# A change to a kernel

A Trainium2 kernel in Tile for eight cores. Each change is traced through the code before it is run; then its result is given, and at the end why.

## The inputs

From the reference program:

~~~python
kernel_name = 'mk_perceiver_d1_seqx_r4_397151'
~~~

The reference program's inputs, by name, type and shape, before any split over the cores:

~~~text
x: bfloat16 [1, 128, 512]
ctx_512: bfloat16 [1, 12544, 128]
L0_xattn_Wq: bfloat16 [512, 512]
L0_xattn_Wkv_expand: bfloat16 [1024, 128]
L0_xattn_Wout: bfloat16 [512, 512]
L0_attn_Wq: bfloat16 [512, 512]
L0_attn_Wk: bfloat16 [512, 512]
L0_attn_Wv: bfloat16 [512, 512]
L0_attn_Wo: bfloat16 [512, 512]
L0_ffn_wg_router: bfloat16 [32, 512]
L0_ffn_w_gate: bfloat16 [32, 512, 352]
L0_ffn_w_up: bfloat16 [32, 512, 352]
L0_ffn_w_down: bfloat16 [32, 352, 512]
L0_ffn_ws_gate: bfloat16 [512, 704]
L0_ffn_ws_up: bfloat16 [512, 704]
L0_ffn_ws_down: bfloat16 [704, 512]
~~~

## The kernel

This version passes the check below.

~~~python
import struct
import concourse.bass as bass
from concourse import mybir
BF = mybir.dt.bfloat16
F32 = mybir.dt.float32
AF = mybir.ActivationFunctionType
ALU = mybir.AluOpType
AX = mybir.AxisListType
CORES = ("core_a", "core_b", "hbm")
GROUPS = [list(range(8))]
EPS = 1e-5
ISD = 32.0 ** -0.5
F = 352
FSH = 88
CAP = 48
HALF = 256
def bf16(v):
    i = struct.unpack("I", struct.pack("f", v))[0]
    i += 0x7FFF + ((i >> 16) & 1)
    return struct.unpack("f", struct.pack("I", i & 0xFFFF0000))[0]
def input_shard_spec():
    return {
        "L0_xattn_Wq": (CORES, None),
        "L0_xattn_Wout": (None, CORES),
        "L0_attn_Wq": (CORES, None),
        "L0_attn_Wk": (CORES, None),
        "L0_attn_Wv": (CORES, None),
        "L0_attn_Wo": (None, CORES),
        "L0_ffn_w_gate": (CORES, None, None),
        "L0_ffn_w_up": (CORES, None, None),
        "L0_ffn_w_down": (CORES, None, None),
        "L0_ffn_ws_gate": (None, CORES),
        "L0_ffn_ws_up": (None, CORES),
        "L0_ffn_ws_down": (CORES, None),
    }
def kernel(tc, ins, outs):
    with tc.manual_schedule(), tc.sbuf_pool(name="w", bufs=1) as wp, tc.sbuf_pool(name="sb", bufs=1) as sb, \
            tc.psum_pool(name="py", bufs=1) as py:
        Kernel(tc, ins, outs[0], wp, sb, py).run()
def bcast(ap, shape):
    return ap.to_broadcast(shape)
class Kernel:
    def __init__(self, tc, ins, out, wp, sb, py):
        self.tc, self.nc, self.out, self.wp, self.sb, self.py = tc, tc.nc, out, wp, sb, py
        self.ins = {k: v[tuple(slice(None) for _ in v.shape)] for k, v in ins.items()}
        self.V, self.S, self.T, self.G = tc.nc.vector, tc.nc.scalar, tc.nc.tensor, tc.nc.gpsimd
    def after(self, inst, on):
        self.tc.add_manual_dep(inst.ins, on.ins.name, mybir.DependencyInfo(mybir.DependencyClass.Sync, mybir.DependencyReason.DATA), reason="pacing")
    def t(self, shape, name, dt=BF):
        return self.sb.tile(shape, dt, name=name)
    def exchange(self, name, src, pattern, kind="repeat", sizes=None):
        dst, sem = self.shared[name]
        inc = self.cc.remote_dma_broadcast_einops(dst[:], src, remote_sem=sem, sizes=sizes, **{kind: pattern})
        self.cc.wait_inc(sem, inc, acquire=[dst[:]])
        return dst
    def fill(self, n, at=None):
        o = self.ya[:, 0:128] if at is None else at
        for _ in range(n):
            self.T.matmul(o, lhsT=self.ones[:], rhs=self.ones[:], start=True, stop=True)
    def bank(self, i, shape, dt=F32):
        return self.py.tile(shape, dt, tag=f"B{i}", bufs=1, name=f"B{i}")
    def dma(self, dst, src):
        return self.nc.sync.dma_start(out=dst, in_=src)
    def load_small(self):
        nc, wp, ins = self.nc, self.wp, self.ins
        self.S.preload_act_table_set("natural_log_exp_and_others")
        w = lambda shape, name, dt=BF: wp.tile(shape, dt, name=name)
        self.xs = w([128, 512], "xs")
        self.dma(self.xs[:], ins["x"][0])
        pid = nc.scalar.partition_id()
        self.wkv = w([128, 128], "wkv")
        wkv_src = ins["L0_xattn_Wkv_expand"].rearrange("(t r) l -> t r l", t=2)
        nc.scalar.dma_start(out=self.wkv[:], in_=wkv_src[:, bass.ds(pid * 64, 64), :])
        self.wq1 = w([64, 512], "wq1")
        self.dma(self.wq1[:], ins["L0_xattn_Wq"])
        self.ctx = w([128, 128], "ctx")
        self.dma(self.ctx[:], ins["ctx_512"][0, 0:128, :])
        self.wo1 = w([128, 4, 64], "wo1")
        self.wo2 = w([128, 4, 64], "wo2")
        self.dma(self.wo2[:], ins["L0_attn_Wo"].rearrange("(j p) c -> p j c", p=128))
        self.bulk("g0")
        self.wqk2 = w([128, 512], "wqk2")
        self.dma(self.wqk2[0:64, :], ins["L0_attn_Wq"])
        self.dma(self.wqk2[64:128, :], ins["L0_attn_Wk"])
        self.bulk("u0")
        self.wv2 = w([64, 512], "wv2")
        self.dma(self.wv2[:], ins["L0_attn_Wv"])
        self.wr = w([32, 512], "wr")
        self.dma(self.wr[:], ins["L0_ffn_wg_router"])
        self.bulk("sd b0")
    def plan_bulk(self):
        wp, ins = self.wp, self.ins
        self.wg = [wp.tile([128, 4, F], BF, name=f"wg{e}") for e in range(4)]
        self.wu = [wp.tile([128, 4, F], BF, name=f"wu{e}") for e in range(4)]
        self.wsg = wp.tile([128, 4, 2, FSH], BF, name="wsg")
        self.wd = wp.tile([128, 4, 3, 512], BF, name="wd")
        self.wsd = wp.tile([FSH, 512], BF, name="wsd")
        q = {}
        for e in range(4):
            q[f"g{e}"] = (self.wg[e][:], ins["L0_ffn_w_gate"][e].rearrange("(j p) f -> p j f", p=128))
            q[f"u{e}"] = (self.wu[e][:], ins["L0_ffn_w_up"][e].rearrange("(j p) f -> p j f", p=128))
        q["sg"] = (self.wsg[:, :, 0, :], ins["L0_ffn_ws_gate"].rearrange("(j p) f -> p j f", p=128))
        q["su"] = (self.wsg[:, :, 1, :], ins["L0_ffn_ws_up"].rearrange("(j p) f -> p j f", p=128))
        wdv = ins["L0_ffn_w_down"]
        for k in range(4):
            q[f"a{k}"] = (self.wd[:, k, 0:2, :], wdv[k, 0:256, :].rearrange("(c p) d -> p c d", p=128))
            q[f"b{k}"] = (self.wd[32:128, k, 2, :], wdv[k, 256:F, :])
        q["sd"] = (self.wsd[:], ins["L0_ffn_ws_down"])
        self.bulk_q = q
    def bulk(self, names, on=None):
        for n in names.split():
            d = self.dma(*self.bulk_q[n])
            if on is not None:
                self.after(d, on)
    def consts(self):
        V, G, wp = self.V, self.G, self.wp
        G.dma_start(out=self.wo1[:], in_=self.ins["L0_xattn_Wout"].rearrange("(j p) c -> p j c", p=128))
        c = {}
        for n in ("ident", "ones", "mean_w", "mask", "maskT", "tri", "ident8", "zero", "nmean_w", "rank"):
            c[n] = wp.tile([128, 128], BF, name=n)
            setattr(self, n, c[n])
        self.epsc = wp.tile([128, 1], F32, name="epsc")
        V.memset(self.ones[:], 1.0)
        V.memset(self.zero[:], 0.0)
        V.memset(self.mean_w[:], 1.0 / 512)
        V.memset(self.nmean_w[:], -1.0 / 512)
        V.memset(self.epsc[:], EPS)
        self.big = wp.tile([128, 2], BF, name="big")
        V.memset(self.big[:], 1.0e36)
        self.slot = wp.tile([128, CAP], F32, name="slot")
        def sel(out, in_, sign, op, fillv):
            G.affine_select(out=out[:], in_=in_[:], pattern=[[-sign, 128]], compare_op=op, fill=fillv, base=0, channel_multiplier=sign)
        sel(self.ident, self.ones, 1, ALU.is_equal, 0.0)
        sel(self.mask, self.zero, 1, ALU.is_ge, -1e30)
        sel(self.maskT, self.zero, -1, ALU.is_ge, -1e30)
        sel(self.tri, self.ones, -1, ALU.is_gt, 0.0)
        V.tensor_scalar(out=self.ident8[:], in0=self.ident[:], scalar1=0.125, scalar2=None, op0=ALU.mult)
        G.iota(self.slot[:], pattern=[[1, CAP]], base=-64, channel_multiplier=0, allow_small_or_imprecise_dtypes=True)
        self.epsw, rest = wp.tile([128, 128], BF, name="epsw"), EPS
        G.memset(self.epsw[:], 0.0)
        for p in (0, 32, 64):
            G.memset(self.epsw[p:p + 1, :], bf16(rest))
            rest -= bf16(rest)
        G.memset(self.wd[0:32, :, 2, :], 0.0)
        self.ht = [self.t([128, 3, 64], f"ht{e}") for e in range(4)]
        self.pw = self.t([128, 4, 64], "pw")
        for h in self.ht:
            G.memset(h[:, :, CAP:64], 0.0)
        G.memset(self.pw[:, :, CAP:64], 0.0)
    def pre_scores(self, banks, first=0):
        if first == 0:
            self.scores = []
        for i, b in enumerate(banks, first):
            p = self.bank(b, [128, 128])
            self.scores.append(p)
            self.T.matmul(p[:], lhsT=self.ident[:], rhs=(self.mask, self.maskT)[i // 2][:], start=True, stop=False)
    def attention(self, q, k, v, name, banks, fills):
        T, V, S = self.T, self.V, self.S
        Sp, STp = self.scores[:2], self.scores[2:]
        hs = lambda ap, h: ap[32 * h:32 * h + 32, :]
        for h in range(2):
            T.matmul(Sp[h][:], lhsT=hs(q, h), rhs=hs(k, h), start=False, stop=True)
        for h in range(2):
            T.matmul(STp[h][:], lhsT=hs(k, h), rhs=hs(q, h), start=False, stop=False)
        fills[0]()
        nmx = [self.t([128, 1], f"nmx{name}{h}") for h in range(2)]
        pt = [self.t([128, 128], f"pt{name}{h}") for h in range(2)]
        sums, junk = self.t([128, 2], f"sums{name}", F32), self.t([128, 128], f"junk{name}")
        with self.nc.allow_low_precision("the max is rounded to bf16, the same in both layouts"):
            for h in range(2):
                V.tensor_reduce(out=nmx[h][:], in_=Sp[h][:], axis=AX.X, op=ALU.max, negate=True)
        fills[1]()
        for h in range(2):
            T.matmul(STp[h][:], lhsT=nmx[h][:].to_broadcast([128, 128]), rhs=self.ident[:], start=False, stop=True)
        for h in range(2):
            S.activation(out=junk[:], in_=Sp[h][:], func=AF.Exp, bias=nmx[h][:], accum_out=sums[:, h:h + 1])
        for h in range(2):
            S.activation(out=pt[h][:], in_=STp[h][:], func=AF.Exp)
        fills[2]()
        rb = self.t([128, 2], f"rb{name}")
        with self.nc.allow_low_precision("an operand of the matmul below"):
            V.reciprocal(out=rb[:], in_=sums[:])
        lb, z = [self.bank(i, [128, 64]) for i in banks]
        for i in (0, 2, 1, 3):
            qh, h = i // 2, i % 2
            T.matmul(lb[32 * i:32 * i + 32, :], lhsT=rb[:, h:h + 1].to_broadcast([128, 32]), rhs=self.ident[:, 64 * qh:64 * qh + 64],
                     start=True, stop=True, tile_position=(0, 32 * i))
        rl = self.t([128, 64], f"rl{name}", F32)
        V.tensor_copy(out=rl[:], in_=lb[:])
        for i in (0, 2, 1, 3):
            qh, h = i // 2, i % 2
            T.matmul(z[32 * i:32 * i + 32, :], lhsT=v[:, 32 * h:32 * h + 32], rhs=pt[h][:, 64 * qh:64 * qh + 64],
                     start=True, stop=True, tile_position=(0, 32 * i))
        zt = self.t([128, 64], f"zt{name}")
        self.z_inst = V.tensor_tensor(out=zt[:], in0=z[:], in1=rl[:], op=ALU.mult)
        return zt
    def turn_out(self, wo, bank, sps, name):
        T = self.T
        tps = self.bank(bank, [128, 4, 128], BF)
        for j in range(4):
            T.matmul(sps, lhsT=wo[:, j, :], rhs=self.nmean_w[:, 0:1], start=(j == 0), stop=(j == 3))
        for j in range(4):
            for d in range(2):
                T.transpose(tps[64 * d:64 * d + 64, j, :], wo[:, j, :], self.ident[:], tile_position=(0, 64 * d))
        nm = self.t([64, 1], f"nm{name}", F32)
        self.V.tensor_copy(out=nm[:], in_=sps)
        return tps, nm
    def center_out(self, tps, nm, cen):
        self.S.activation(out=cen[:, 0:512], in_=tps[0:64].rearrange("p a b -> p (a b)"), func=AF.Identity, bias=nm[:])
    def gather_out(self, cen, name):
        return self.exchange(f"w{name}", cen[:], "R (a b) f -> S (R b) a f", sizes={"a": 4, "b": 16})
    def raw_out(self, tps, name):
        raw = self.t([128, 512], f"wraw{name}")
        self.S.copy(out=raw[:], in_=tps[:].rearrange("p a b -> p (a b)"))
        return raw
    def gather_z(self, z, name):
        return self.exchange(f"z{name}", z[:], "R (x b) f -> S (R b) x f", sizes={"x": 8, "b": 16})
    def pre_residual(self, banks, lhs, rhs):
        self.xr = [self.bank(i, [128, 128]) for i in banks]
        for j, o in enumerate(self.xr):
            self.T.matmul(o[:], lhsT=lhs(j), rhs=rhs(j), start=True, stop=False)
    def residual(self, wfull, zall, name, after=()):
        T, V, S = self.T, self.V, self.S
        xt = [self.t([128, 128], f"xt{name}{j}") for j in range(4)]
        sq = [self.t([128, 128], f"sq{name}{j}") for j in range(4)]
        for j, o in enumerate(self.xr):
            for a in range(4):
                T.matmul(o[:].rearrange("p (q f) -> p q f", q=2), lhsT=wfull[:, a, 128 * j:128 * j + 128],
                         rhs=zall[:].rearrange("p (q a) f -> p q a f", q=2)[:, :, a, :], start=False, stop=(a == 3))
            for f in dict(after).get(j, ()):
                f()
            if j % 2 == 0:
                V.tensor_copy(xt[j][:], o[:])
                V.tensor_tensor(out=sq[j][:], in0=xt[j][:], in1=xt[j][:], op=ALU.mult)
            elif j == 3:
                S.activation(out=sq[j][:], in_=o[:], func=AF.Square)
                S.copy(out=xt[j][:], in_=o[:])
            else:
                S.copy(out=xt[j][:], in_=o[:])
                S.activation(out=sq[j][:], in_=o[:], func=AF.Square)
        return xt, sq
    def rstds(self, what, dt=F32, eps=False):
        S = self.S
        lns = [self.t(shape, f"ln{name}", F32) for _, shape, name in what]
        rs = [self.t(shape, f"r{name}", dt) for _, shape, name in what]
        for (vps, shape, _), ln in zip(what, lns):
            S.activation(out=ln[:], in_=vps, func=AF.Ln, bias=self.epsc[0:shape[0], :] if eps else 0.0, scale=1.0)
        for ln, r in zip(lns, rs):
            S.activation(out=r[:], in_=ln[:], func=AF.Exp, scale=-0.5)
        return rs
    def rstd(self, vps, shape, name, dt=F32, eps=False):
        return self.rstds(((vps, shape, name),), dt, eps)[0]
    def run(self):
        sb = self.sb
        self.plan_bulk()
        self.load_small()
        self.consts()
        self.b7 = self.bank(7, [128, 512])
        self.ya = self.b7[:, 0:256]
        shapes = {"w1": [128, 4, 512], "z1": [128, 8, 64], "w2": [128, 4, 544], "z2": [128, 8, 64],
                  "ya": [128, 8, HALF // 8], "yb": [128, 8, 64 - HALF // 8],
                  "fa": [128, 8, HALF // 8], "fb": [128, 8, 64 - HALF // 8]}
        tiles = {n: self.t(shape, f"x_{n}") for n, shape in shapes.items()}
        with self.tc.collective(replica_groups=GROUPS, shared_outs=[t[:] for t in tiles.values()], sems=len(tiles)) as cc:
            self.cc = cc
            self.shared = {n: (tiles[n], sem) for n, sem in zip(tiles, cc.sems)}
            x2t, sq2 = self.attention_layers()
            self.experts(x2t, sq2)
    def attention_layers(self):
        T, V, S, G = self.T, self.V, self.S, self.G
        xs, ident = self.xs, self.ident
        wo1, wo2 = self.wo1, self.wo2
        self.fill(13)
        self.pre_scores((5, 6, 3, 4))
        st, mv = self.t([128, 6], "st", F32), self.t([128, 2], "mv", F32)
        V.bn_stats(out=st[:], in_=xs[:])
        V.bn_aggr(out=mv[:], in_=st[:])
        xps = self.bank(0, [128, 4, 128], BF)
        for j in range(4):
            T.transpose(xps[:, j, :], xs[:, 128 * j:128 * j + 128], ident[:])
        tps = self.bank(1, [128, 4, 64], BF)
        for j in range(4):
            T.transpose(tps[:, j, :], self.wq1[:, 128 * j:128 * j + 128], ident[0:64, 0:64])
        cps = self.bank(2, [128, 128], BF)
        T.transpose(cps[:], self.ctx[:], ident[:])
        self.fill(4)
        xt0, wq1t = self.t([128, 4, 128], "xt0"), self.t([128, 4, 64], "wq1t")
        ctxt, wkvt = self.t([128, 128], "ctxt"), self.t([128, 128], "wkvt")
        S.activation(out=wq1t[:], in_=tps[:], func=AF.Copy, scale=ISD)
        for i in (0, 2):
            V.tensor_copy(out=xt0[:, i:i + 2, :], in_=xps[:, i:i + 2, :])
        r1 = self.rstd(mv[:, 1:2], [128, 1], "1", BF, True)
        V.tensor_copy(out=ctxt[:], in_=cps[:])
        m512 = self.t([128, 1], "m512", F32)
        V.tensor_scalar(out=m512[:], in0=mv[:, 0:1], scalar1=512.0, scalar2=None, op0=ALU.mult)
        wsum = self.b7[:, 320:384]
        for j in range(4):
            T.matmul(wsum, lhsT=self.nmean_w[:], rhs=wq1t[:, j, :], start=(j == 0), stop=(j == 3))
        wkps = self.bank(0, [128, 128], BF)
        T.transpose(wkps[:], self.wkv[:], ident[:])
        mw = self.t([128, 64], "mw")
        V.tensor_scalar(out=mw[:], in0=wsum, scalar1=m512[:], scalar2=None, op0=ALU.mult)
        S.copy(out=wkvt[:], in_=wkps[:])
        qps, rps = self.bank(1, [64, 128]), self.bank(2, [64, 128])
        T.matmul(rps[:], lhsT=r1[:].to_broadcast([128, 64]), rhs=ident[:], start=True, stop=True)
        for j in range(4):
            T.matmul(qps[:], lhsT=wq1t[:, j, :], rhs=xt0[:, j, :], start=(j == 0), stop=False)
        T.matmul(qps[:], lhsT=mw[:], rhs=ident[:], start=False, stop=True)
        kps, vps = self.bank(0, [64, 128]), self.b7[:, 386:450]
        T.matmul(kps[:], lhsT=wkvt[:, 0:64], rhs=ctxt[:], start=True, stop=True)
        k1, v1, q1 = self.t([64, 128], "k1"), self.t([128, 64], "v1"), self.t([64, 128], "q1")
        rb1 = self.t([64, 128], "rb1", F32)
        V.tensor_copy(out=rb1[:], in_=rps[:])
        S.copy(out=k1[:], in_=kps[:])
        V.tensor_tensor(out=q1[:], in0=qps[:], in1=rb1[:], op=ALU.mult)
        out1 = self.turn_out(wo1, 2, self.b7[0:64, 384:385], "1")
        wfull, wraw = [], []
        xc = self.t([128, 512], "xc")
        def mid():
            cen = self.t([64, 512], "wcen1")
            self.center_out(*out1, cen)
            wfull.append(self.gather_out(cen, "1"))
            T.matmul(vps, lhsT=ctxt[:], rhs=wkvt[:, 64:128], start=True, stop=True)
            self.fill(6)
        def centre():
            V.tensor_copy(out=v1[:], in_=vps)
            for i in range(2):
                V.tensor_scalar(out=xc[:, 256 * i:256 * i + 256], in0=xs[:, 256 * i:256 * i + 256], scalar1=mv[:, 0:1], scalar2=None, op0=ALU.subtract)
        wrj, nmr, wrc = self.t([32, 512], "wrj"), self.t([32, 1], "nmr", F32), self.t([32, 512], "wrc")
        def routers():
            self.fill(4)
            S.activation(out=wrj[:], in_=self.wr[:], func=AF.Identity, scale=-1.0 / 512, accum_out=nmr[:])
            wraw.append(self.raw_out(out1[0], "1"))
        z1 = self.attention(q1[:], k1[:], v1, "1", (0, 1), (mid, centre, routers))
        wraw1, = wraw
        zi1 = self.z_inst
        zall1 = self.gather_z(z1, "1")
        out2 = self.turn_out(wo2, 5, self.b7[0:64, 385:386], "2")
        tps = self.bank(4, [128, 4, 128], BF)
        for j in range(4):
            T.transpose(tps[:, j, :], self.wqk2[:, 128 * j:128 * j + 128], ident[:])
        wqkt, wvt, wrt = self.t([128, 4, 128], "wqkt"), self.t([128, 4, 64], "wvt"), self.t([128, 4, 32], "wrt")
        V.tensor_scalar(out=wrc[:], in0=self.wr[:], scalar1=nmr[:], scalar2=None, op0=ALU.add)
        V.tensor_scalar(out=wqkt[:, :, 0:64], in0=tps[:, :, 0:64], scalar1=ISD, scalar2=None, op0=ALU.mult)
        cen2 = self.t([64, 544], "wcen2")
        self.center_out(*out2, cen2)
        wraw2 = self.raw_out(out2[0], "2")
        tps2 = self.bank(3, [128, 4, 64], BF)
        for j in range(4):
            T.transpose(tps2[:, j, :], self.wv2[:, 128 * j:128 * j + 128], ident[0:64, 0:64])
        rps = self.b7[:, 128:256].rearrange("p (a b) -> p a b", b=32)
        for j in range(4):
            T.matmul(rps[:, j, :], lhsT=wrc[:, 128 * j:128 * j + 128], rhs=ident[0:32, 0:32], start=True, stop=True)
        V.tensor_copy(out=wrt[:], in_=rps)
        V.tensor_copy(out=wqkt[:, :, 64:128], in_=tps[:, :, 64:128])
        V.tensor_copy(out=wvt[:], in_=tps2[:])
        wfull2 = []
        def logit_weights():
            mps = self.b7[0:64, 256:288]
            for j in range(4):
                T.matmul(mps, lhsT=wo2[:, j, :], rhs=wrt[:, j, :], start=(j == 0), stop=(j == 3))
            V.tensor_copy(out=cen2[:, 512:544], in_=mps)
            wfull2.append(self.gather_out(cen2, "2"))
        self.pre_residual((0, 2, 6, 1), lambda j: xc[:, 128 * j:128 * j + 128], lambda j: ident[:])
        self.bulk("g1 sg u1 g2 su b1", on=zi1)
        x1t, sq1 = self.residual(wfull[0], zall1, "1")
        qkps, rbps, rcps = self.bank(4, [64, 2, 128]), self.bank(3, [64, 128]), self.bank(2, [128, 1])
        def qk(i, js):
            for j in js:
                T.matmul(qkps[:, i, :], lhsT=wqkt[:, j, 64 * i:64 * i + 64], rhs=x1t[j][:], start=(j == 0), stop=(j == 3))
        def var(js):
            for j in js:
                T.matmul(rbps[:], lhsT=self.mean_w[:, 0:64], rhs=sq1[j][:], start=False, stop=(j == 3))
        qk(0, range(2))
        T.matmul(rbps[:], lhsT=self.ones[:, 0:64], rhs=self.epsw[:], start=True, stop=False)
        var(range(2))
        qk(0, (2,))
        var((2, 3))
        qk(0, (3,))
        qk(1, range(4))
        T.matmul(rcps[:], lhsT=self.epsw[:], rhs=self.ones[:, 0:1], start=True, stop=False)
        for j in range(4):
            T.matmul(rcps[:], lhsT=sq1[j][:], rhs=self.mean_w[:, 0:1], start=False, stop=(j == 3))
        rb2, rc1 = self.rstd(rbps[:], [64, 128], "b2"), self.rstd(rcps[:], [128, 1], "c1")
        logit_weights()
        v2ps = self.bank(0, [128, 64])
        for j in range(4):
            T.matmul(v2ps[:], lhsT=x1t[j][:], rhs=wvt[:, j, :], start=(j == 0), stop=(j == 3))
        self.pre_scores((6, 1, 5, 3))
        self.fill(3)
        qk2 = self.t([64, 2, 128], "qk2")
        V.tensor_tensor(out=qk2[:], in0=qkps[:], in1=rb2[:].unsqueeze(1).to_broadcast([64, 2, 128]), op=ALU.mult)
        v2 = self.t([128, 64], "v2")
        V.tensor_scalar(out=v2[:], in0=v2ps[:], scalar1=rc1[:], scalar2=None, op0=ALU.mult)
        z2 = self.attention(qk2[:, 0, :], qk2[:, 1, :], v2, "2", (2, 0), (lambda: self.fill(10), lambda: None, lambda: self.fill(4)))
        self.bulk("u2 g3 u3 a0 a1 a2 a3 b2 b3", on=self.z_inst)
        zall2 = self.gather_z(z2, "2")
        V.scalar_tensor_tensor(out=self.rank[:], in0=self.ident[:], scalar=-64.0, in1=self.tri[:], op0=ALU.mult, op1=ALU.add)
        self.vpid = self.nc.vector.partition_id()
        self.pre_residual((6, 1, 5, 3), lambda j: ident[:], lambda j: x1t[j][:])
        self.ya, self.yb = self.b7[:, 0:HALF], self.bank(4, [128, 512 - HALF])
        halves = self.halves = ((self.ya, 0, HALF), (self.yb, HALF, 512))
        for y, n0, n1 in halves:
            T.matmul(y[:], lhsT=self.ident8[:], rhs=xs[:, n0:n1], start=True, stop=False)
        for z, wraw in ((z1, wraw1), (z2, wraw2)):
            for y, n0, n1 in halves:
                for d in range(2):
                    s = slice(64 * d, 64 * d + 64)
                    T.matmul(y[s, :], lhsT=z[s, :], rhs=wraw[s, n0:n1], start=False, stop=False, tile_position=(64 * d, 64 * d))
        self.lps, self.vps = self.bank(0, [128, 34]), self.bank(2, [128, 1])
        T.matmul(self.lps[:, 32:34], lhsT=self.ones[:], rhs=self.big[:], start=True, stop=True)
        T.matmul(self.vps[:], lhsT=self.epsw[:], rhs=self.ones[:, 0:1], start=True, stop=False)
        for j in range(4):
            T.matmul(self.lps[:, 0:32], lhsT=x1t[j][:], rhs=wrt[:, j, :], start=(j == 0), stop=False)
        w2 = wfull2[0]
        def logits():
            for a in range(4):
                for q in range(2):
                    T.matmul(self.lps[64 * q:64 * q + 64, 0:32], lhsT=zall2[:, 4 * q + a, :], rhs=w2[:, a, 512:544],
                             start=False, stop=(a == 3), tile_position=(0, 64 * q))
        return self.residual(w2, zall2, "2", ((3, (logits,)),))
    def experts(self, x2t, sq2):
        T, V, S, t, ident = self.T, self.V, self.S, self.t, self.ident
        halves = self.halves
        lps, sps, vps = self.lps, self.bank(6, [128, 2 * FSH]), self.vps
        shared = lambda j: T.matmul(sps[:], lhsT=x2t[j][:], rhs=self.wsg[:, j].rearrange("p a b -> p (a b)"), start=(j == 0), stop=(j == 3))
        xps = [self.bank(b, [128, 2, 128], BF) for b in (1, 3)]
        turn = lambda j: T.transpose(xps[j // 2][:, j % 2, :], x2t[j][:], ident[:])
        turn(0)
        turn(1)
        for j in range(4):
            T.matmul(vps[:], lhsT=sq2[j][:], rhs=self.mean_w[:, 0:1], start=False, stop=(j == 3))
        turn(2)
        turn(3)
        for j in range(3):
            shared(j)
        cps = self.bank(5, [128, 32])
        m8 = t([128, 8], "m8", F32)
        V.max(out=m8[:], in_=lps[:])
        mr = t([128, 32], "mr", F32)
        V.match_replace(out=mr[:], in_to_replace=m8[:], in_values=lps[:, 0:32], imm_value=-3.0e38)
        sel = t([128, 32], "sel")
        V.tensor_tensor(out=sel[:], in0=mr[:], in1=lps[:, 0:32], op=ALU.not_equal)
        T.matmul(cps[:], lhsT=self.rank[:], rhs=sel[:], start=True, stop=True)
        shared(3)
        rc2 = self.rstd(vps[:], [128, 1], "c2")
        lg = t([128, 32], "lg", F32)
        V.tensor_copy(lg[:], lps[:, 0:32])
        x2n = [t([128, 256], f"x2n{i}") for i in range(2)]
        S.activation(out=x2n[0][:], in_=xps[0][:].rearrange("p a b -> p (a b)"), func=AF.Copy, scale=rc2[:])
        V.tensor_scalar(out=x2n[1][:], in0=xps[1][:].rearrange("p a b -> p (a b)"), scalar1=rc2[:], scalar2=None, op0=ALU.mult)
        pm, pms = [], []
        for e0, n in ((0, 1), (1, 1), (2, 2)):
            m = t([128, n, CAP], f"pm{e0}")
            V.tensor_tensor(out=m[:], in0=self.slot[:].unsqueeze(1).to_broadcast([128, n, CAP]),
                            in1=cps[:, bass.ds(self.vpid * 4 + e0, n)].unsqueeze(2).to_broadcast([128, n, CAP]), op=ALU.is_equal)
            pm += [m[:, i, :] for i in range(n)]
            pms.append((e0, n, m))
            if e0 == 0:
                nb = t([128, 1], "nb", F32)
                V.tensor_scalar(out=nb[:], in0=m8[:, 2:3], scalar1=rc2[:], scalar2=-1.0, op0=ALU.mult, op1=ALU.mult)
                ex, sall = t([128, 32], "ex", F32), t([128, 1], "sall", F32)
                S.activation(out=ex[:], in_=lg[:], func=AF.Exp, bias=nb[:], scale=rc2[:], accum_out=sall[:])
        def gather(e, banks):
            xe = []
            for i, b in enumerate(banks):
                n = 4 // len(banks)
                o, x = self.bank(b, [128, n, CAP]), t([128, n, CAP], f"xe{e}{i}")
                for j in range(n):
                    k = n * i + j
                    T.matmul(o[:, j, :], lhsT=x2n[k // 2][:, 128 * (k % 2):128 * (k % 2) + 128], rhs=pm[e], start=True, stop=True)
                (S.copy if i else V.tensor_copy)(out=x[:], in_=o[:])
                xe += [x[:, j, :] for j in range(n)]
            return xe
        def gate_up(e, xe, bank):
            o = self.bank(bank, [128, 2, 3, CAP])
            for i, w in enumerate((self.wg[e], self.wu[e])):
                for c, f0 in enumerate((0, 128, F - 128)):
                    for j in range(4):
                        T.matmul(o[:, i, c, :], lhsT=w[:, j, f0:f0 + 128], rhs=xe[j], start=(j == 0), stop=(j == 3))
            return o
        def act(e, o):
            sg = t([128, 3, CAP], f"sg{e}", F32)
            S.activation(out=sg[:], in_=o[:, 0], func=AF.Silu)
            V.tensor_tensor(out=self.ht[e][:, :, 0:CAP], in0=o[:, 1], in1=sg[:], op=ALU.mult)
        xe = [gather(0, (1, 3)), gather(1, (0,))]
        es, stop6 = t([128, 32], "es", F32), t([128, 1], "stop6", F32)
        V.scalar_tensor_tensor(out=es[:], in0=ex[:], scalar=1.0, in1=sel[:], op0=ALU.mult, op1=ALU.mult, accum_out=stop6[:])
        den, rden = t([128, 1], "den", F32), t([128, 1], "rden", F32)
        V.scalar_tensor_tensor(out=den[:], in0=sall[:], scalar=1e-20, in1=stop6[:], op0=ALU.mult, op1=ALU.add)
        V.reciprocal(out=rden[:], in_=den[:])
        wsel = t([128, 4], "wsel", F32)
        V.tensor_scalar(out=wsel[:], in0=es[:, bass.ds(self.vpid * 4, 4)], scalar1=rden[:], scalar2=None, op0=ALU.mult)
        for e0, n, m in pms:
            self.G.tensor_tensor(out=self.pw[:, e0:e0 + n, 0:CAP], in0=m[:], in1=wsel[:, e0:e0 + n].unsqueeze(2).to_broadcast([128, n, CAP]), op=ALU.mult)
        xe.append(gather(2, (2,)))
        o0 = gate_up(0, xe[0], 5)
        xe.append(gather(3, (1,)))
        s_sh, h_sh = t([128, FSH], "s_sh", F32), t([128, FSH], "h_sh")
        S.activation(out=s_sh[:], in_=sps[:, 0:FSH], func=AF.Silu, scale=rc2[:])
        V.scalar_tensor_tensor(out=h_sh[:], in0=sps[:, FSH:2 * FSH], scalar=rc2[:], in1=s_sh[:], op0=ALU.mult, op1=ALU.mult)
        act(0, o0)
        o1 = gate_up(1, xe[1], 3)
        act(1, o1)
        o2 = gate_up(2, xe[2], 0)
        act(2, o2)
        o3 = gate_up(3, xe[3], 6)
        wps, pwt = self.bank(2, [128, 2, 128], BF), t([128, 2, 128], "pwt")
        for p in range(2):
            T.transpose(wps[:, p, :], self.pw[:, 2 * p:2 * p + 2, :].rearrange("p e s -> p (e s)"), ident[:])
        V.tensor_copy(pwt[:], wps[:])
        sps2, ht_sh = self.bank(1, [FSH, 128], BF), t([FSH, 128], "ht_sh")
        T.transpose(sps2[:], h_sh[:], ident[:])
        S.copy(out=ht_sh[:], in_=sps2[:])
        act(3, o3)
        def down(p, i, bank, copy):
            y, n0, n1 = halves[i]
            o, ye = self.bank(bank, [128, n1 - n0]), t([128, n1 - n0], f"ye{p}{i}")
            for c in range(3):
                for k in range(2):
                    T.matmul(o[64 * k:64 * k + 64, :], lhsT=self.ht[2 * p + k][:, c, :], rhs=self.wd[:, 2 * p + k, c, n0:n1],
                             start=(c == 0), stop=(c == 2), tile_position=(0, 64 * k))
            copy(out=ye[:], in_=o[:])
            return ye
        def scatter(p, i, ye, stop=False):
            T.matmul(halves[i][0][:], lhsT=pwt[:, p, :], rhs=ye[:], start=False, stop=stop)
        def shared_down(i):
            T.matmul(halves[i][0][:], lhsT=ht_sh[:], rhs=self.wsd[:, halves[i][1]:halves[i][2]], start=False, stop=False)
        ye = {(0, 0): down(0, 0, 5, S.copy), (0, 1): down(0, 1, 3, V.tensor_copy)}
        ye[1, 0] = down(1, 0, 0, S.copy)
        ye[1, 1] = down(1, 1, 2, S.copy)
        shared_down(0)
        scatter(0, 0, ye[0, 0])
        scatter(1, 0, ye[1, 0], True)
        shared_down(1)
        scatter(0, 1, ye[0, 1])
        scatter(1, 1, ye[1, 1], True)
        parts = []
        for i, (y, n0, n1) in enumerate(halves):
            ysb = self.t([128, 8, (n1 - n0) // 8], f"ysb{i}")
            (S.copy if i else V.tensor_copy)(out=ysb[:].rearrange("p s f -> p (s f)"), in_=y[:])
            parts.append(self.exchange("yb" if i else "ya", ysb[:], "R p S f -> S p R f", kind="rearrange"))
        for i, (y, n0, n1) in enumerate(halves):
            r = self.t([128, (n1 - n0) // 8], f"red{i}")
            with self.nc.allow_low_precision("the result is bf16"):
                V.tensor_reduce(out=r[:], in_=parts[i][:].rearrange("p r f -> p f r"), axis=AX.X, op=ALU.add)
            fin = self.exchange("fb" if i else "fa", r[:], "R p f -> S p R f")
            (self.nc.sync if i else self.nc.scalar).dma_start(out=self.out[0][:, n0:n1], in_=fin[:].rearrange("p r f -> p (r f)"))
~~~

## The check

Each version is built for the chip and then run in the instruction-level simulator with its race detector on. The run must end, and the outputs must be finite and agree with the reference within bounds. A version can fail by a data race, a semaphore race, a deadlock, NaN or inf, wrong values, a read of memory that it has not written, or a refusal by the build. The simulator fills memory that was never written with NaN and refuses most reads of bytes that still belong to an earlier tile. Tile gives a tile its slot at its first write; tiles of one tag take their slots in the order in which the code first writes them, while other ready work may be reordered; a deadlock over slots is found when the kernel is built.

## Change 1, to the kernel above

~~~diff
--- before.py
+++ after.py
@@ -147,35 +147,36 @@
         for h in self.ht:
             G.memset(h[:, :, CAP:64], 0.0)
         G.memset(self.pw[:, :, CAP:64], 0.0)
-    def pre_scores(self, banks, first=0):
-        if first == 0:
-            self.scores = []
-        for i, b in enumerate(banks, first):
-            p = self.bank(b, [128, 128])
+    def pre_scores(self, banks):
+        self.scores = []
+        for i, b in enumerate(banks):
+            p = self.bank(b, [128, 2, 128] if i == 2 else [128, 128])
             self.scores.append(p)
-            self.T.matmul(p[:], lhsT=self.ident[:], rhs=(self.mask, self.maskT)[i // 2][:], start=True, stop=False)
+            rhs = self.maskT[:].unsqueeze(1).to_broadcast([128, 2, 128]) if i == 2 else self.mask[:]
+            self.T.matmul(p[:], lhsT=self.ident[:], rhs=rhs, start=True, stop=False)
     def attention(self, q, k, v, name, banks, fills):
         T, V, S = self.T, self.V, self.S
-        Sp, STp = self.scores[:2], self.scores[2:]
+        Sp, STp = self.scores[:2], self.scores[2]
         hs = lambda ap, h: ap[32 * h:32 * h + 32, :]
         for h in range(2):
             T.matmul(Sp[h][:], lhsT=hs(q, h), rhs=hs(k, h), start=False, stop=True)
         for h in range(2):
-            T.matmul(STp[h][:], lhsT=hs(k, h), rhs=hs(q, h), start=False, stop=False)
+            T.matmul(STp[:, h, :], lhsT=hs(k, h), rhs=hs(q, h), start=False, stop=False)
         fills[0]()
         nmx = [self.t([128, 1], f"nmx{name}{h}") for h in range(2)]
-        pt = [self.t([128, 128], f"pt{name}{h}") for h in range(2)]
-        sums, junk = self.t([128, 2], f"sums{name}", F32), self.t([128, 128], f"junk{name}")
+        pt = self.t([128, 2, 128], f"pt{name}")
+        sums = self.t([128, 2], f"sums{name}", F32)
+        ps = [self.t([128, 128], f"ps{name}{h}") for h in range(2)]
         with self.nc.allow_low_precision("the max is rounded to bf16, the same in both layouts"):
             for h in range(2):
                 V.tensor_reduce(out=nmx[h][:], in_=Sp[h][:], axis=AX.X, op=ALU.max, negate=True)
         fills[1]()
         for h in range(2):
-            T.matmul(STp[h][:], lhsT=nmx[h][:].to_broadcast([128, 128]), rhs=self.ident[:], start=False, stop=True)
-        for h in range(2):
-            S.activation(out=junk[:], in_=Sp[h][:], func=AF.Exp, bias=nmx[h][:], accum_out=sums[:, h:h + 1])
-        for h in range(2):
-            S.activation(out=pt[h][:], in_=STp[h][:], func=AF.Exp)
+            T.matmul(STp[:, h, :], lhsT=nmx[h][:].to_broadcast([128, 128]), rhs=self.ident[:], start=False, stop=True)
+        S.activation(out=ps[0][:], in_=Sp[0][:], func=AF.Exp, bias=nmx[0][:])
+        S.activation(out=ps[1][:], in_=Sp[1][:], func=AF.Exp, bias=nmx[1][:], accum_out=sums[:, 1:2])
+        S.activation(out=pt[:], in_=STp[:], func=AF.Exp)
+        V.tensor_reduce(out=sums[:, 0:1], in_=ps[0][:], axis=AX.X, op=ALU.add)
         fills[2]()
         rb = self.t([128, 2], f"rb{name}")
         with self.nc.allow_low_precision("an operand of the matmul below"):
@@ -189,7 +190,7 @@
         V.tensor_copy(out=rl[:], in_=lb[:])
         for i in (0, 2, 1, 3):
             qh, h = i // 2, i % 2
-            T.matmul(z[32 * i:32 * i + 32, :], lhsT=v[:, 32 * h:32 * h + 32], rhs=pt[h][:, 64 * qh:64 * qh + 64],
+            T.matmul(z[32 * i:32 * i + 32, :], lhsT=v[:, 32 * h:32 * h + 32], rhs=pt[:, h, 64 * qh:64 * qh + 64],
                      start=True, stop=True, tile_position=(0, 32 * i))
         zt = self.t([128, 64], f"zt{name}")
         self.z_inst = V.tensor_tensor(out=zt[:], in0=z[:], in1=rl[:], op=ALU.mult)
@@ -271,7 +272,7 @@
         xs, ident = self.xs, self.ident
         wo1, wo2 = self.wo1, self.wo2
         self.fill(13)
-        self.pre_scores((5, 6, 3, 4))
+        self.pre_scores((5, 6, 3))
         st, mv = self.t([128, 6], "st", F32), self.t([128, 2], "mv", F32)
         V.bn_stats(out=st[:], in_=xs[:])
         V.bn_aggr(out=mv[:], in_=st[:])
@@ -378,15 +379,15 @@
         var((2, 3))
         qk(0, (3,))
         qk(1, range(4))
+        logit_weights()
         T.matmul(rcps[:], lhsT=self.epsw[:], rhs=self.ones[:, 0:1], start=True, stop=False)
         for j in range(4):
             T.matmul(rcps[:], lhsT=sq1[j][:], rhs=self.mean_w[:, 0:1], start=False, stop=(j == 3))
         rb2, rc1 = self.rstd(rbps[:], [64, 128], "b2"), self.rstd(rcps[:], [128, 1], "c1")
-        logit_weights()
         v2ps = self.bank(0, [128, 64])
         for j in range(4):
             T.matmul(v2ps[:], lhsT=x1t[j][:], rhs=wvt[:, j, :], start=(j == 0), stop=(j == 3))
-        self.pre_scores((6, 1, 5, 3))
+        self.pre_scores((6, 1, 5))
         self.fill(3)
         qk2 = self.t([64, 2, 128], "qk2")
         V.tensor_tensor(out=qk2[:], in0=qkps[:], in1=rb2[:].unsqueeze(1).to_broadcast([64, 2, 128]), op=ALU.mult)
~~~

### Trace

1. The hunks, in the diff's order.
 - `pre_scores`: drops `first` and makes three tiles. The third is `[128, 2, 128]` F32, filled by one matmul whose moving operand is `maskT` with a zero-step middle dimension.
 - `attention`: `STp` becomes one tile in one bank, with heads at `[:, h, :]`. `pt` becomes `[128, 2, 128]`, `junk` becomes two `ps` tiles, and one Exp covers both heads. `sums[:, 0:1]` now comes from a Vector reduce.
 - The `z` matmul reads `pt[:, h, ...]`.
 - The first call becomes `(5, 6, 3)`, so bank 4 is dropped. The second becomes `(6, 1, 5)`, so bank 3 is dropped.
 - `logit_weights()` moves ahead of the `rcps` matmuls.

2. The mask matmul. The third tile holds 2 × 128 × 4 = 1024 bytes per partition, inside a 2 KiB bank. The moving operand has 256 columns, under 512. `unsqueeze(1).to_broadcast([128, 2, 128])` repeats 128 bf16 columns twice, and the shapes of output and operand match. For i = 0 and 1, `self.mask[:]` is used, as the old `i // 2` chose. For i = 2, `maskT` covers both heads. This operand closes.

3. Accumulation bits. Would one head's matmul clear the other head's partial sum, now that both share a bank? Only the mask matmul carries `start=True`, and it writes all 256 columns in all four quadrants. The score matmuls and the bias matmuls carry `start=False`, so each adds onto set bits: mask, then score, then minus the max. `stop=True` on head 0 has no effect on the bits by the Trainium skill's PSUM page. The sums are arithmetically right if the writes land.

4. Concurrency of the score matmuls. `hs = lambda ap, h: ap[32 * h:32 * h + 32, :]` gives operands on partitions 0 to 31 for h = 0 and 32 to 63 for h = 1. With K = 32, the row position follows from the start partition, so head 0 sits on row tile 0 and head 1 on row tile 32. The issue order on TensorE is now:
 - `Sp[0]`: rows 0-31, bank 5.
 - `Sp[1]`: rows 32-63, bank 6.
 - `STp[:, 0, :]`: rows 0-31, bank 3, columns 0-127.
 - `STp[:, 1, :]`: rows 32-63, bank 3, columns 128-255.

 The output of each has 128 partitions, so both write all four quadrants of bank 3. Is anything placed between the last two? They are successive trips of the loop `for h in range(2): T.matmul(STp[:, h, :], lhsT=hs(k, h), rhs=hs(q, h), start=False, stop=False)`. No semaphore, no other engine's work and no full-row matmul stands between them.

5. Does queue order suffice? The Trainium skill's page "PSUM — Partial Sum Buffer" says that different row tiles may not access one PSUM bank at the same time, that software must keep them apart, and that such a pair in one bank and quadrant was measured to raise a collision. Disjoint columns do not help, since the rule is per bank and quadrant. The page "TensorE: Matmul & The Clock Gate" states that matmuls on different row groups run concurrently, starting about 4 ns apart, and a 128-column stream lasts over 50 ns. The two streams therefore overlap. Two TensorE instructions get only queue order from the framework, which does not separate row tiles. This is an unordered pair of writes to one bank.

6. Did the earlier code have the same pair? `STp[0]` and `STp[1]` were banks 3 and 4 in the first attention and 5 and 3 in the second, so each row tile had its own bank. Other half-array matmuls need a look. `T.matmul(y[s, :], lhsT=z[s, :], ...)` uses row tiles 0 and 64, but writes partitions 0-63 and 64-127, which are different quadrants. The `lb` and `z` matmuls use K = 128 with differing column tiles. The mask matmul before the scores uses all 128 rows, which overlap either row tile. None of these is the same hazard, so the pair is new.

7. The second attention repeats it. `qk2[:, 0, :]` and `qk2[:, 1, :]` have 64 partitions, heads at 0 and 32 again, and `STp` is bank 5. The same two adjacent matmuls write it.

8. Softmax sums. Is `sums[:, 0:1]` read before it is written? `V.tensor_reduce(out=sums[:, 0:1], in_=ps[0][:], ...)` follows the Exp that writes `ps[0]`, and `V.reciprocal(out=rb[:], in_=sums[:])` follows both writers. The framework's tile tracking adds the waits. The output is F32, so the low-precision guard is not needed. Summing bf16-rounded values is within rounding of the old sum. Both `ps` tiles are distinct, so nothing is overwritten.

9. `pt` and `z`. The Exp writes `[128, 2, 128]` from a same-shaped PSUM tile, one bank, a ScalarE read that is legal. Both heads' bias matmuls precede it. `pt[:, h, 64 * qh:64 * qh + 64]` selects the old columns. This closes.

10. Bank tags. Bank 4 is next used by the `wqk2` transposes, now its first tile. Bank 3 keeps `rbps` until the second residual, after the Ln that reads it. Bank 5 waits for both readers of `out2[0]`, `center_out` and `raw_out`, which are earlier. No slot cycle appears.

11. `logit_weights` moved. It uses `b7[0:64, 256:288]`, whose four matmuls stay contiguous, and reads `wrt`, already copied. `cen2` columns 0-511 come from `center_out`, earlier. The exchange of "w2" still precedes that of "z2". No new ordering problem shows.

12. Weighing. The only fault found is the pair of `STp` score matmuls from row tiles 0 and 32 writing one bank with nothing between them. It is met in the first attention and does not depend on scheduling choices elsewhere. The forecast is a failure as a PSUM bank conflict, reported as a race. The remaining doubt is whether the checker models TensorE against itself.

Verdict before the run: it fails with a data race (chance of passing: 21 in 100).

### Result

The version failed with a data race.

~~~text
concourse.bass_interp.WorkerRaceCondition: Worker process crashed during simulation: 1 (exit code 1), 2 (exit code 1), 3 (exit code 1), 4 (exit code 1), 5 (exit code 1), 6 (exit code 1), 7 (exit code 1), 8 (exit code 1)
Worker 1 raised bass_rust.PsumBankConflict: PSUM bank conflict (core 0): PE WRITE(B3_216) and the earlier PE WRITE(B3_216) both use PSUM bank 3, partitions 0-31, and nothing orders them: the earlier instruction is PE instruction #112 and engine PE is only synchronized with PE instructions through #82. PSUM collision: two Tensor Engine matmuls from different row tiles (stationary operands at SBUF partitions 0 and 32, tiling mode 32x128) write the same PSUM bank quadrant (partitions 0-127 and 0-127) without ordering. The PE array runs different row tiles of one tiling mode concurrently; on trn2  [cut]
Prior Instruction I-299 :  PE Matmult out=[dt.float32@B3_216_set:[[256, 128], [1, 128]]] in=[dt.bfloat16@q1_273_set:[[128, 32], [1, 128]], dt.bfloat16@k1_271_set:[[128, 32], [1, 128]]] start_tensor_calc=False stop_tensor_calc=False tile_size=(32, 128) tile_position=(0, 0) ldweights=False  layer=timed_kernel
Current Instruction I-300 :  PE Matmult out=[dt.float32@B3_216_set+128:[[256, 128], [1, 128]]] in=[dt.bfloat16@q1_273_set+4096:[[128, 32], [1, 128]], dt.bfloat16@k1_271_set+4096:[[128, 32], [1, 128]]] start_tensor_calc=False stop_tensor_calc=False tile_size=(32, 128) tile_position=(32, 0) ldweights=False  layer=timed_kernel
Prior Instruction Traceback:
File "kernel.py", line 39, in kernel
Kernel(tc, ins, outs[0], wp, sb, py).run()
File "kernel.py", line 268, in run
x2t, sq2 = self.attention_layers()
File "kernel.py", line 335, in attention_layers
z1 = self.attention(q1[:], k1[:], v1, "1", (0, 1), (mid, centre, routers))
~~~

## Trying a fix

Steps 4, 5 and 7 hold: I-299 and I-300 are `STp` heads 0 and 1, tile positions (0, 0) and (32, 0), in bank 3. #112 lies beyond #82, so the repair tried here is to supply a wait covering head 0 before head 1, in both attentions.

~~~diff
--- before.py
+++ after.py
@@ -159,8 +159,7 @@
         Sp, STp = self.scores[:2], self.scores[2]
         hs = lambda ap, h: ap[32 * h:32 * h + 32, :]
+        T.matmul(STp[:, 0, :], lhsT=hs(k, 0), rhs=hs(q, 0), start=False, stop=False)
         for h in range(2):
             T.matmul(Sp[h][:], lhsT=hs(q, h), rhs=hs(k, h), start=False, stop=True)
-        for h in range(2):
-            T.matmul(STp[:, h, :], lhsT=hs(k, h), rhs=hs(q, h), start=False, stop=False)
         fills[0]()
         nmx = [self.t([128, 1], f"nmx{name}{h}") for h in range(2)]
@@ -173,4 +172,6 @@
         fills[1]()
         for h in range(2):
+            if h == 1:
+                T.matmul(STp[:, 1, :], lhsT=hs(k, 1), rhs=hs(q, 1), start=False, stop=False)
             T.matmul(STp[:, h, :], lhsT=nmx[h][:].to_broadcast([128, 128]), rhs=self.ident[:], start=False, stop=True)
         S.activation(out=ps[0][:], in_=Sp[0][:], func=AF.Exp, bias=nmx[0][:])
~~~

`STp` head 0 now precedes `Sp[0]`. The head 0 bias matmul waits for `nmx[0]`, whose reduce waited for `Sp[0]`; head 1's score follows it, hence is ordered after head 0's write. Set bits keep every addition, and the single Exp stays. The new neighbour is a full-row bias matmul before a 32-row score in one bank, like the existing `ident8` matmul before the `y[s, :]` ones. A later hidden fault remains the main risk, and a modest one. Chance of passing: 85 in 100.

The patched version stopped with an error in the simulator.

~~~text
concourse.bass_interp.WorkerFailure: Worker process crashed during simulation: 1 (exit code 1), 2 (exit code 1), 3 (exit code 1), 4 (exit code 1), 5 (exit code 1), 6 (exit code 1), 7 (exit code 1), 8 (exit code 1)
Worker 1 raised RuntimeError: I-323: start=False matmul into B3_216 outside an open accumulation group in that PSUM bank (none started, already stopped, or the data belongs to another group): missing start=True?
(The other workers' errors are in this exception's `raised`, and on stderr.)
~~~

### A second try, on top of the first

The first fault no longer shows: no bank conflict is reported, and the run stops at a second fault that it hid. The message says that I-323, a `start=False` matmul into B3_216, found no open accumulation group in its bank. The mask matmul opens one group over both heads of `STp`. The loop then issues the head 0 bias matmul with `stop=True`, and next head 1's score, likely I-323, into columns 128 to 255. Those columns were never stopped, so the close counts for the bank. Change 1 set this off by putting both heads in one bank while each bias matmul still stopped; its head 1 bias would have met the same close. The repair must leave the group open until the last write, head 1's bias. The shared line serves both attentions.

~~~diff
--- before.py
+++ after.py
@@ -174,5 +174,5 @@
             if h == 1:
                 T.matmul(STp[:, 1, :], lhsT=hs(k, 1), rhs=hs(q, 1), start=False, stop=False)
-            T.matmul(STp[:, h, :], lhsT=nmx[h][:].to_broadcast([128, 128]), rhs=self.ident[:], start=False, stop=True)
+            T.matmul(STp[:, h, :], lhsT=nmx[h][:].to_broadcast([128, 128]), rhs=self.ident[:], start=False, stop=(h == 1))
         S.activation(out=ps[0][:], in_=Sp[0][:], func=AF.Exp, bias=nmx[0][:])
         S.activation(out=ps[1][:], in_=Sp[1][:], func=AF.Exp, bias=nmx[1][:], accum_out=sums[:, 1:2])
~~~

With `stop=(h == 1)` the group opened by the mask stays open through head 0's bias and head 1's score, and the last bias closes it before the Exp reads both heads. Stop does not alter the bits, so the sums are unchanged, and the order through `nmx[0]` stays. The risk is that closing in columns 128 to 255 leaves head 0's columns open for the read; the message's bank-wide close speaks against it. Later code has yet to run. Chance of passing: 84 in 100.

The patched version passed the check.

The pass confirms that one group may stay open over both heads until head 1's bias, and that the wait through `nmx[0]` satisfies the detector in both attentions; the patched version was not run on a chip. The row-tile fault is cured with the shared bank and single Exp kept. It gives up head 1's transposed score running before the max reduce. The second try only satisfies the simulator's record of open groups, since the stop flag changes nothing in the PSUM bits. Its words on a close that counts for the whole bank go too far: in the kernel that passes, `logits` stops partitions 0 to 63 of `lps` and then still adds to partitions 64 to 127 of that bank with `start=False`. The close reaches the other columns of the same partitions, and both heads of `STp` use all 128.

## Why change 1 failed

The deciding rule is on the Trainium skill's PSUM page: different row tiles may not write one bank and quadrant at once, and queue order does not separate them. Before the change, each head's `STp` had a bank of its own.

The second fault has another rule. In this kernel the simulator refuses a `start=False` matmul into partitions of a bank where the accumulation group has already been stopped, even at other columns, so with these matmuls a group that covers both heads must be stopped only at its last write there. Before the change, each `stop=True` closed only its own head's bank.

On a chip the first fault harms too: the skill reports error 1004 for such pairs at four or more fp32 columns, and here there are 128. The early stop would not, since by the same page the stop flag has no observable effect. Not run on a chip here.

The trace in hindsight. The forecast was right, and by the real cause. Steps 4 and 5 decided it. The result settles the doubt in step 12, "whether the checker models TensorE against itself": it does. The trace missed a second fault: step 3 weighed `stop=True` on head 0 by the bits alone, where its statement holds, but not by the simulator's record of open groups. Step 7's repeat in the second attention ran only in the patched version, with the new order. The Vector sum of step 8 and the moved `logit_weights()` of step 11 remain there, which supports closing both under this check.

To carry over. When a change merges per-head PSUM tiles into one bank, check the SBUF start partitions of the matmul operands: matmuls from different row tiles that write the same bank and quadrants, with no wait between them, can collide even at disjoint columns. Check also that the shared accumulation group is stopped, in the partitions it covers, only at its last write there.
